# A change to a kernel

A Trainium2 kernel in raw Bass. Each change is traced through the code before it is run; then its result is given, and at the end why.

## The inputs

From the reference program:

~~~python
kernel_name = 'mk_vit_tower_d1_tok_img768_r4_ecd18a'
~~~

The reference program's inputs, by name, type and shape:

~~~text
x: float32 [2, 32, 128, 128]
L0_tok_conv_w: float32 [128, 32, 8, 8]
L0_tok_conv_b: float32 [128]
L0_tok_ln1_g: float32 [2, 128]
L0_tok_ln1_b: float32 [2, 128]
L0_tok_qkv_w: float32 [2, 128, 1536]
L0_tok_out_w: float32 [2, 512, 128]
L0_tok_out_b: float32 [2, 128]
L0_tok_ln2_g: float32 [2, 128]
L0_tok_ln2_b: float32 [2, 128]
L0_tok_ff1_w: float32 [2, 128, 512]
L0_tok_ff1_b: float32 [2, 512]
L0_tok_ff2_w: float32 [2, 512, 128]
L0_tok_ff2_b: float32 [2, 128]
L0_tok_lnf_g: float32 [128]
L0_tok_lnf_b: float32 [128]
L0_tok_head_w: float32 [128, 192]
L0_tok_head_b: float32 [192]
L0_attn_W_qkv: float32 [192, 576]
L0_attn_W_out: float32 [192, 192]
L0_attn_b_out: float32 [192]
L0_ffn_w_fc: float32 [768, 192]
L0_ffn_b_fc: float32 [768]
L0_ffn_w_proj: float32 [192, 768]
L0_ffn_b_proj: float32 [192]
L0_ffn_alpha_e: float32 [3]
L0_ffn_alpha_r: float32 [3]
~~~

## The kernel

This version passes the check below. Parts that the changes do not touch are left out, as marked.

~~~python
from contextlib import ExitStack
import numpy as np
import concourse.bass as bass
from concourse import mybir
F32 = mybir.dt.float32
F32R = mybir.dt.float32r
ALU = mybir.AluOpType
ACT = mybir.ActivationFunctionType
AX_X = mybir.AxisListType.X
P = 128
IMAGES, LAYERS = 2, 2
CHANNELS, SIDE, PATCH = 32, 128, 8
TOKENS = (SIDE // PATCH) ** 2
TILES = TOKENS // P
D = 128
KCONV = CHANNELS * PATCH * PATCH // P
# ... lines 17 to 21 left out
E = 192
EC = 96
ECH = E // EC
EA, EB = 128, 64
HG = 6
KVW = EC + HG
H3, D3 = 12, 16
HMAX = 768
HC = HMAX // P
EMBED, RATIO = (96, 144, 192), (2, 3, 4)
MIX = len(EMBED) * len(RATIO)
SEG = 48
HSEG, ESEG = HMAX // SEG, E // SEG
# ... lines 35 to 37 left out
for _name, _n in (("conv_b", 1), ("ln1_g", LAYERS), ("ln1_b", LAYERS), ("ln2_g", LAYERS), ("ln2_b", LAYERS),
                  ("ff1_b", LAYERS * FC), ("lnf_g", 1), ("lnf_b", 1), ("b_fc", HC)):
    COL[_name] = (sum(n for _, n in COL.values()), _n)
NCOL = sum(n for _, n in COL.values())
ROW, _at = {}, 0
for _name, _n in (("out_b", LAYERS * D), ("ff2_b", LAYERS * D), ("head_b", E), ("b_out", E), ("b_proj", E)):
    ROW[_name] = _at
# ... lines 45 to 54 stand in the diff
            return ctx.enter_context(nc.sbuf_tensor(name, shape, dt))
        def sem(name):
            return ctx.enter_context(nc.semaphore(name))
        def per_image(name, shape, dt=F32):
            return [sb(f"{name}{i}", shape, dt) for i in range(IMAGES)]
        def parts(name, shape):
            return sb(f"{name}_hi", shape, F32R), sb(f"{name}_lo", shape, F32R)
        small_sb = sb("small_sb", [P, P + KVW + NCOL])
        ident = small_sb[:, 0:P]
        headmask = small_sb[0:EC, P:P + KVW]
# ... lines 65 to 71 stand in the diff
        qkvw = [sb(f"qkvw{l}", [P, 3 * INNER]) for l in range(LAYERS)]
        qkw_parts = [parts(f"qkw{l}", [P, 2 * INNER]) for l in range(LAYERS)]
        ff1w_parts = [parts(f"ff1w{l}", [P, FF]) for l in range(LAYERS)]
        aqkvw = sb("aqkvw", [P, ECH, 3 * E])
        fcw = sb("fcw", [P, ECH, HMAX])
        aqkvw_parts = parts("aqkvw", [P, ECH, 3 * E])
        fcw_parts = parts("fcw", [P, ECH, HMAX])
        restw = [sb(f"restw{l}", [P, PAIRS * D + FF + FC * D]) for l in range(LAYERS)]
        rows_sb = sb("rows_sb", [P, NROW])
        mix_sb = sb("mix_sb", [MIX, HMAX + E + EB + HSEG + ESEG + 2])
# ... lines 82 to 87 left out
        ones = sb("ones", [P, E])
# ... lines 89 to 95 left out
        projb = sb("projb", [P, E])
# ... lines 97 to 104 left out
        def bias_row(name, n=0, width=D):
            at = ROW[name] + n * width
            return rows_sb[:, at:at + width]
# ... lines 108 to 111 left out
        stats = per_image("stats", [P, TILES, 9])
# ... lines 113 to 123 left out
        rksum = per_image("rksum", [P, PAIRS])
        nqmax = per_image("nqmax", [P, TILES, HEADS])
        qsum = per_image("qsum", [P, TILES, HEADS])
# ... lines 127 to 132 stand in the diff
        ykey = sb("ykey", [P, INNER])
        ctxbd = sb("ctxbd", [P, PAIRS, P])
        cw = sb("cw", [P, PAIRS, D])
        hid = sb("hid", [P, FC, TOKENS])
        spare = embed_sb[:].rearrange("p c n -> p (c n)")
# ... lines 138 to 145 left out
        hid3 = [patches1_sb[:, HC * i:HC * (i + 1), :] for i in range(IMAGES)]
# ... lines 147 to 150 left out
        qT3 = [patches1_sb[0:EC, IMAGES * HC + ECH * i:IMAGES * HC + ECH * (i + 1), :] for i in range(IMAGES)]
        attT3 = [qkvw[0][0:EC, i * ECH * TOKENS:(i + 1) * ECH * TOKENS].rearrange("p (c t) -> p c t", c=ECH)
                 for i in range(IMAGES)]
        outs_at = att_at + IMAGES * TILES * E
# ... lines 155 to 160 stand in the diff
        TURN1_BANK = [bank[4], bank[2], bank[3], bank[2]]
        TURN2_BANK = [bank[4], bank[6], bank[7], bank[4]]
        Q_BANK = [(bank[7], bank[1]), (bank[4], bank[3]), (bank[5], bank[1]), (bank[6], bank[2])]
        K_BANK = [(bank[5], bank[4]), (bank[6], bank[1]), (bank[3], bank[0]), (bank[3], bank[5])]
        KT_BANK = [(bank[2], bank[1]), (bank[0], bank[6]), (bank[4], bank[7]), (bank[5], bank[1])]
        QT_BANK = [(bank[5], bank[7]), (bank[0], bank[5]), (bank[3], bank[0]), (bank[7], bank[0])]
        ATT_BANK = [(bank[4], bank[3]), (bank[3], bank[7]), (bank[2], bank[2]), (bank[5], bank[2])]
        FF1_BANK = [(bank[4], bank[7]), (bank[0], bank[5]), (bank[4], bank[2]), (bank[5], bank[3])]
        FF2_BANK = [(bank[3], bank[0]), (bank[6], bank[4]), (bank[0], bank[7]), (bank[5], bank[4])]
        YK_BANK = [bank[4], bank[1], bank[4], bank[4]]
        CTX_BANK = [bank[7], bank[2], bank[0], bank[6]]
        CW_BANK = [bank[2], bank[6], bank[3], bank[3]]
# ... lines 173 to 176 left out
        TURN4_BANK = [bank[3], bank[5]]
        TURN4_REST_BANK = [bank[4], bank[1]]
        V3_BANK = [bank[3], bank[0]]
        CTX3_BANK = [bank[1], bank[6]]
        Q3_BANK = [bank[6], bank[3]]
        NUM3_BANK = [bank[1], bank[6]]
        AT3_BANK = [bank[5], bank[1]]
        ATT3_BANK = [bank[2], bank[7]]
        QK3_BANK = [(bank[5], bank[1]), (bank[3], bank[7])]
# ... lines 186 to 195 stand in the diff
            sem(n) for n in ("centred3", "centred_last", "coefficients_ready", "context3_done", "context3_ready", "context_block_ready_act",))
        context_block_ready_dve, context_done, context_out_done, context_scaled_ready, conv_done, denominator3_ready = (
            sem(n) for n in ("context_block_ready_dve", "context_done", "context_out_done", "context_scaled_ready", "conv_done", "denominator3_ready",))
        deviation1_ready, deviation2_ready, deviation3_ready, deviation4_ready, deviation_last_ready, fc3_done = (
            sem(n) for n in ("deviation1_ready", "deviation2_ready", "deviation3_ready", "deviation4_ready", "deviation_last_ready", "fc3_done",))
        ff1_done, ff1_weight_low, ff2_done, ff_in_high, ff_in_low, ff_in_ready = (
            sem(n) for n in ("ff1_done", "ff1_weight_low", "ff2_done", "ff_in_high", "ff_in_low", "ff_in_ready",))
        gelu3_ready, gelu_ready, h_and_proj_bias, h_mid, h_ready, head_done = (
            sem(n) for n in ("gelu3_ready", "gelu_ready", "h_and_proj_bias", "h_mid", "h_ready", "head_done",))
        head_in_ready, high3, high4, inverse3_ready, k_done, k_exp_ready = (
            sem(n) for n in ("head_in_ready", "high3", "high4", "inverse3_ready", "k_done", "k_exp_ready",))
        k_inverse_ready, k_max_ready, k_tokens_act, k_tokens_dve, k_turned, key_weight_high = (
            sem(n) for n in ("k_inverse_ready", "k_max_ready", "k_tokens_act", "k_tokens_dve", "k_turned", "key_weight_high",))
        key_weight_low0, keys_of_y_done, keys_of_y_ready_act, keys_of_y_ready_dve, last_turned, low3 = (
            sem(n) for n in ("key_weight_low0", "keys_of_y_done", "keys_of_y_ready_act", "keys_of_y_ready_dve", "last_turned", "low3",))
        low4, mean1_ready, mean2_ready, mean3_ready, mean4_ready, mean_last_ready = (
            sem(n) for n in ("low4", "mean1_ready", "mean2_ready", "mean3_ready", "mean4_ready", "mean_last_ready",))
        moments1_done, moments2_done, moments3_done, moments4_done, moments_done, moments_last_done = (
            sem(n) for n in ("moments1_done", "moments2_done", "moments3_done", "moments4_done", "moments_done", "moments_last_done",))
        normalised2, normalised4, numerators3_done, out3_done, out_ready, phi3_exp_ready = (
            sem(n) for n in ("normalised2", "normalised4", "numerators3_done", "out3_done", "out_ready", "phi3_exp_ready",))
        phi3_plus_one_ready, phi3_ready, proj3_done, proj_masks_ready, q3_columns, q3_turned = (
            sem(n) for n in ("phi3_plus_one_ready", "phi3_ready", "proj3_done", "proj_masks_ready", "q3_columns", "q3_turned",))
        q_columns_act, q_done, q_exp_ready, q_inverse_ready, q_max_ready, q_normalised = (
            sem(n) for n in ("q_columns_act", "q_done", "q_exp_ready", "q_inverse_ready", "q_max_ready", "q_normalised",))
        q_shifted, q_sum_ready, q_turned, qk3_done, query_weight_high, rest_high3 = (
            sem(n) for n in ("q_shifted", "q_sum_ready", "q_turned", "qk3_done", "query_weight_high", "rest_high3",))
        rest_high4, turned3, turned4, v3_done, v3_ready, x_and_ff2_bias = (
            sem(n) for n in ("rest_high4", "turned3", "turned4", "v3_done", "v3_ready", "x_and_ff2_bias",))
        x_mid, x_new, x_ready, xn_turned, y_high, y_low = (
# ... lines 226 to 231 stand in the diff
        @block.sync
        def _(sp):
            def load(dst, src, name):
                sp.dma_start(dst, src).then_inc(loaded[name], 16)
            def load_embed(n):
                at = slice(CONV_AT[n], CONV_AT[n + 1])
                sp.dma_start(embed_sb[:, at, :], embed0[:, at, :]).then_inc(loaded_embed[n], 16)
            def load_patches(n):
                at = slice(PATCH_AT[n], PATCH_AT[n + 1])
                sp.dma_start(patches1_sb[:, at, :], patches1[:, at, :]).then_inc(loaded_patches[n], 16)
# ... lines 242 to 260 stand in the diff
            load(restw[0][:], rest_w[0], "rest0")
            load(qkvw[1][:], qkv_w[1], "qkv1")
            load(restw[1][:], rest_w[1], "rest1")
            load(fcw[:], fc_w, "fc")
            load(projw[:], proj_w, "proj")
            load(aoutw[:], aout_w, "aout")
# ... lines 267 to 275 left out
        def _(pe):
            def warm_up(dst, n):
                for _ in range(n):
                    mm = nc.tensor.matmul(dst[:, 0:E], ones[:, 0:P], ones[:], start=True, stop=True)
                return mm
            def conv(i, first, last):
                for c in range(first, last):
                    for t in range(TILES):
# ... lines 284 to 295 stand in the diff
                return mm
            def turn3(dst, dst_rest, src):
                for t in range(TILES):
                    nc.tensor.transpose(dst[:, t * P:(t + 1) * P], src[:, t, 0:EA], ident)
                    mm = nc.tensor.transpose(dst_rest[0:EB, t * P:(t + 1) * P], src[:, t, EA:E], ident)
                return mm
            def q_high(s, t):
                l, i = divmod(s, IMAGES)
                for part in range(2):
                    mm = nc.tensor.matmul(Q_BANK[s][t][:], yT_hi[i][:, t * P:(t + 1) * P],
                                          qkw_parts[l][part][:, 0:INNER], start=(part == 0), stop=False)
                return mm
            def q_low(s, t):
                l, i = divmod(s, IMAGES)
                return nc.tensor.matmul(Q_BANK[s][t][:], yT_lo[i][:, t * P:(t + 1) * P],
                                        qkw_parts[l][0][:, 0:INNER], start=False, stop=True)
            def k_high(s, c):
                l, i = divmod(s, IMAGES)
                for part in range(2):
                    mm = nc.tensor.matmul(K_BANK[s][c // 2][:, (c % 2) * TOKENS:(c % 2 + 1) * TOKENS],
# ... lines 316 to 318 left out
            def k_low(s, c):
                l, i = divmod(s, IMAGES)
                return nc.tensor.matmul(K_BANK[s][c // 2][:, (c % 2) * TOKENS:(c % 2 + 1) * TOKENS],
                                        qkw_parts[l][0][:, INNER + c * P:INNER + (c + 1) * P], yT_lo[i][:],
                                        start=False, stop=True)
            def turn_k(s, t, half):
                for c in (2 * half, 2 * half + 1):
                    mm = nc.tensor.transpose(KT_BANK[s][t][:, c * P:(c + 1) * P], kexp[:, c, t * P:(t + 1) * P], ident)
                return mm
            def turn_q(s, t):
                for c in range(PAIRS):
                    mm = nc.tensor.transpose(QT_BANK[s][t][:, c * P:(c + 1) * P], qn[:, t, c * P:(c + 1) * P], ident)
# ... lines 331 to 334 left out
            def context(s, half):
                for p in (2 * half, 2 * half + 1):
                    at = 2 * INNER + p * P
                    mm = nc.tensor.matmul(CTX_BANK[s][:, p * P:(p + 1) * P], qkvw[s // IMAGES][:, at:at + P],
                                          ykey[:, p * P:(p + 1) * P], start=True, stop=True)
                return mm
            def context_out(s):
                for p in range(PAIRS):
                    mm = nc.tensor.matmul(CW_BANK[s][:, p * D:(p + 1) * D], ctxbd[:, p, :], outw(s // IMAGES, p),
                                          start=True, stop=True)
                return mm
            def attend(s, t, half):
                for c in (2 * half, 2 * half + 1):
                    mm = nc.tensor.matmul(ATT_BANK[s][t][:, 0:D], qT[:, t, c * P:(c + 1) * P], cw[:, c, :],
                                          start=(c == 0), stop=(c == PAIRS - 1))
                return mm
            def ff1_high(s, c):
                l, i = divmod(s, IMAGES)
                for part in range(2):
                    mm = nc.tensor.matmul(FF1_BANK[s][c // 2][:, (c % 2) * TOKENS:(c % 2 + 1) * TOKENS],
# ... lines 355 to 361 left out
            def ff2(s, c):
                for t in range(TILES):
                    mm = nc.tensor.matmul(FF2_BANK[s][t][:, 0:D], hid[:, c, t * P:(t + 1) * P],
# ... lines 365 to 371 left out
            def mix_proj_masks():
                for c in range(HC):
                    at = c * (ESEG + 1)
                    mm = nc.tensor.matmul(MIX_BANK[1][:, at:at + ESEG + 1], mask_h[:, c * P:(c + 1) * P],
# ... lines 376 to 379 left out
            def head(i, t):
                return nc.tensor.matmul(HEAD_BANK[i][:, t * E:(t + 1) * E], yT[i][:, t * P:(t + 1) * P], headw[:],
                                        start=True, stop=True)
            def rows192(dst, i, t, at, stages):
                tile = slice(t * P, (t + 1) * P)
                if "high" in stages:
                    nc.tensor.matmul(dst, yT3_hi[i][:, tile], aqkvw_parts[0][:, 0, at], start=True, stop=False)
                    mm = nc.tensor.matmul(dst, yT3_hi[i][:, tile], aqkvw_parts[1][:, 0, at], start=False, stop=False)
                if "low" in stages:
                    nc.tensor.matmul(dst, yT3_lo[i][:, tile], aqkvw_parts[0][:, 0, at], start=False, stop=False)
                    nc.tensor.matmul(dst, yT3_rest[i][:, tile], aqkvw_parts[0][:, 1, at], start=False, stop=False)
                    mm = nc.tensor.matmul(dst, yT3_rest[i][:, tile], aqkvw_parts[1][:, 1, at], start=False, stop=True)
# ... lines 392 to 398 left out
            def context3(i):
                for c in range(ECH):
                    for t in range(TILES):
                        mm = nc.tensor.matmul(CTX3_BANK[i][0:EC, c * KVW:(c + 1) * KVW],
# ... lines 403 to 405 left out
            def turn_heads(dst, src):
                for t in range(TILES):
                    for c in range(ECH):
                        at = c * TOKENS + t * P
                        mm = nc.tensor.transpose(dst[0:EC, at:at + P], src[:, t, c * EC:(c + 1) * EC], ident)
                return mm
            def numerators3(i):
                for t in range(TILES):
                    for c in range(ECH):
                        at = (t * ECH + c) * KVW
                        mm = nc.tensor.matmul(NUM3_BANK[i][:, at:at + KVW], qT3[i][:, c, t * P:(t + 1) * P],
                                              kv3[i][:, c, :], start=True, stop=True)
                return mm
            def attend3(i, t):
                for c in range(ECH):
                    mm = nc.tensor.matmul(ATT3_BANK[i][:, t * E:(t + 1) * E], attT3[i][:, c, t * P:(t + 1) * P],
# ... lines 422 to 432 left out
                return nc.tensor.matmul(PROJ3_BANK[i][t][:, 0:E], hid3[i][:, c, t * P:(t + 1) * P], projw[:, c, :],
                                        start=(c == 0), stop=(c == HC - 1))
            pe.wait_ge(consts_set, 1)
# ... lines 436 to 481 stand in the diff
            pe.wait_ge(q_normalised, 1)
            turn_q(0, 0).then_inc(q_turned, 1)
            pe.wait_ge(k_tokens_dve, 1)
# ... lines 485 to 487 left out
            pe.wait_ge(y_ready, 4)
# ... lines 489 to 493 left out
            pe.wait_ge(loaded["v0"], 16)
            context(0, 0).then_inc(context_done, 1)
            pe.wait_ge(y_low, 2)
            k_low(1, 0).then_inc(k_done, 1)
            k_high(1, 1)
            k_high(1, 2)
            k_low(1, 1).then_inc(k_done, 1)
            k_low(1, 2).then_inc(k_done, 1)
# ... lines 502 to 504 left out
            k_low(1, 3).then_inc(k_done, 1)
            q_high(1, 0)
            q_low(1, 0).then_inc(q_done, 1)
            q_high(1, 1)
            q_low(1, 1).then_inc(q_done, 1)
            pe.wait_ge(context_block_ready_act, 1)
            pe.wait_ge(context_block_ready_dve, 1)
            pe.wait_ge(loaded["rest0"], 16)
            context_out(0).then_inc(context_out_done, 1)
            pe.wait_ge(q_normalised, 2)
# ... lines 515 to 517 left out
            pe.wait_ge(k_exp_ready, 8)
# ... lines 519 to 836 left out
        def _(dve):
# ... lines 838 to 841 left out
            def mean_and_variance(i, t, of):
                return nc.vector.bn_aggr(mv[i][:, t, :], of[i][:, t, :])
# ... lines 844 to 867 left out
            def qk_low_part(l, half):
                at = slice(half * INNER, (half + 1) * INNER)
                return low_part(qkw_parts[l][1][:, at], qkvw[l][:, at], qkw_parts[l][0][:, at])
# ... lines 871 to 877 left out
            def q_max(s, t):
                return nc.vector.tensor_reduce(nqmax[s % IMAGES][:, t, :], by_head(Q_BANK[s][t][:]), AX_X, ALU.max,
                                               negate=True)
# ... lines 881 to 890 left out
            def evict(dst, src):
                return nc.vector.tensor_copy(dst, src)
# ... lines 893 to 948 left out
            nc.vector.memset(ones[:], 1.0).then_inc(consts_set, 1)
            nc.vector.memset(minus_half[:], -0.5).then_inc(consts_set, 1)
            for i in range(IMAGES):
                nc.vector.memset(stats[i][:, :, 6:8], 0.0).then_inc(consts_set, 1)
                nc.vector.memset(stats[i][:, :, 8:9], D * EPS_LN).then_inc(consts_set, 1)
# ... lines 954 to 957 left out
            nc.vector.memset(aqkvw_parts[1][EB:P, 1, :].bitcast(F32), 0.0).then_inc(consts_set, 1)
            nc.vector.memset(fcw_parts[1][EB:P, 1, :].bitcast(F32), 0.0).then_inc(consts_set, 1)
            dve.wait_ge(conv_done, 1)
            moments(0, 0, CONV_BANK[0][0][:, 0:D]).then_inc(moments_done, 1)
            dve.wait_ge(consts_set, 15)
            dve.wait_ge(moments_done, 1)
# ... lines 964 to 993 stand in the diff
            dve.wait_ge(consts_set, 1)
            dve.wait_ge(loaded["mix"], 16)
            mixing_coefficients().then_inc(coefficients_ready, 1)
            dve.wait_ge(q_max_ready, 2)
# ... lines 998 to 1001 left out
            q_inverse_sum(0, 0).then_inc(q_inverse_ready, 1)
            dve.wait_ge(conv_done, 3)
            moments(1, 0, CONV_BANK[1][0][:, 0:D]).then_inc(moments_done, 1)
            dve.wait_ge(k_turned, 2)
            evict(ktok[:, 0, :], KT_BANK[0][0][:]).then_inc(k_tokens_dve, 1)
            dve.wait_ge(moments_done, 3)
            mean_and_variance(1, 0, stats).then_inc(mean1_ready, 1)
            dve.wait_ge(mean1_ready, 3)
            dve.wait_ge(x_ready, 3)
            centre_and_gain(1, 0).then_inc(centred1, 1)
            dve.wait_ge(conv_done, 4)
            moments(1, 1, CONV_BANK[1][1][:, 0:D]).then_inc(moments_done, 1)
            widen_offset()
            dve.wait_ge(moments_done, 4)
            mean_and_variance(1, 1, stats).then_inc(mean1_ready, 1)
            dve.wait_ge(x_ready, 4)
            dve.wait_ge(mean1_ready, 4)
            centre_and_gain(1, 1).then_inc(centred1, 1)
            dve.wait_ge(deviation1_ready, 2)
            scale_and_offset(1, 0).then_inc(y_ready, 1)
            dve.wait_ge(centred1, 4)
            scale_and_offset(1, 1).then_inc(y_ready, 1)
# ... lines 1024 to 1058 left out
            q_inverse_sum(1, 1).then_inc(q_inverse_ready, 1)
            add_attention(0, 0).then_inc(x_mid, 1)
            dve.wait_ge(attention_done, 4)
            add_attention(0, 1).then_inc(x_mid, 1)
            dve.wait_ge(x_mid, 1)
            moments(0, 0, x[0][:, 0, :]).then_inc(moments2_done, 1)
            dve.wait_ge(x_mid, 2)
            moments(0, 1, x[0][:, 1, :]).then_inc(moments2_done, 1)
            dve.wait_ge(moments2_done, 1)
            mean_and_variance(0, 0, stats).then_inc(mean2_ready, 1)
            dve.wait_ge(moments2_done, 2)
            mean_and_variance(0, 1, stats).then_inc(mean2_ready, 1)
# ... lines 1071 to 1076 left out
            normalise(0, 0, x, D).then_inc(normalised2, 1)
            normalise(0, 1, x, D).then_inc(normalised2, 1)
# ... lines 1079 to 1081 left out
            add_attention(1, 0).then_inc(x_mid, 1)
            dve.wait_ge(x_mid, 3)
            moments(1, 0, x[1][:, 0, :]).then_inc(moments2_done, 1)
            dve.wait_ge(attention_done, 8)
            add_attention(1, 1).then_inc(x_mid, 1)
            dve.wait_ge(moments2_done, 3)
            mean_and_variance(1, 0, stats).then_inc(mean2_ready, 1)
            dve.wait_ge(x_mid, 4)
            moments(1, 1, x[1][:, 1, :]).then_inc(moments2_done, 1)
            dve.wait_ge(moments2_done, 4)
            mean_and_variance(1, 1, stats).then_inc(mean2_ready, 1)
            dve.wait_ge(deviation2_ready, 2)
            normalise(1, 0, x, D).then_inc(normalised2, 1)
            normalise(1, 1, x, D).then_inc(normalised2, 1)
# ... lines 1096 to 1101 stand in the diff
            moments(0, 0, x[0][:, 0, :]).then_inc(moments1_done, 1)
            dve.wait_ge(x_new, 2)
            moments(0, 1, x[0][:, 1, :]).then_inc(moments1_done, 1)
            dve.wait_ge(moments1_done, 1)
            mean_and_variance(0, 0, stats).then_inc(mean1_ready, 1)
            dve.wait_ge(moments1_done, 2)
            mean_and_variance(0, 1, stats).then_inc(mean1_ready, 1)
            dve.wait_ge(mean1_ready, 5)
            centre_and_gain(2, 0).then_inc(centred1, 1)
            dve.wait_ge(deviation1_ready, 3)
            dve.wait_ge(centred1, 5)
            scale_and_offset(2, 0).then_inc(y_ready, 1)
            centre_and_gain(2, 1).then_inc(centred1, 1)
            dve.wait_ge(centred1, 6)
            scale_and_offset(2, 1).then_inc(y_ready, 1)
# ... lines 1117 to 1122 stand in the diff
            moments(1, 0, x[1][:, 0, :]).then_inc(moments1_done, 1)
            dve.wait_ge(x_new, 4)
            moments(1, 1, x[1][:, 1, :]).then_inc(moments1_done, 1)
            dve.wait_ge(moments1_done, 3)
            mean_and_variance(1, 0, stats).then_inc(mean1_ready, 1)
            dve.wait_ge(moments1_done, 4)
            mean_and_variance(1, 1, stats).then_inc(mean1_ready, 1)
            dve.wait_ge(mean1_ready, 7)
            centre_and_gain(3, 0).then_inc(centred1, 1)
            dve.wait_ge(k_done, 10)
            k_max(2, 0).then_inc(k_max_ready, 1)
            dve.wait_ge(mean1_ready, 8)
            centre_and_gain(3, 1).then_inc(centred1, 1)
            dve.wait_ge(deviation1_ready, 4)
            dve.wait_ge(centred1, 7)
            scale_and_offset(3, 0).then_inc(y_ready, 1)
            dve.wait_ge(centred1, 8)
            scale_and_offset(3, 1).then_inc(y_ready, 1)
            dve.wait_ge(k_done, 12)
            k_max(2, 1).then_inc(k_max_ready, 1)
            q_max(2, 0).then_inc(q_max_ready, 1)
            dve.wait_ge(y_high, 4)
            low_part(yT_lo[1][:], TURN1_BANK[3][:, 0:TOKENS], yT_hi[1][:]).then_inc(y_low, 1)
            dve.wait_ge(q_max_ready, 5)
            q_shift(2, 0).then_inc(q_shifted, 1)
            dve.wait_ge(k_done, 14)
            k_max(3, 0).then_inc(k_max_ready, 1)
            q_max(2, 1).then_inc(q_max_ready, 1)
            dve.wait_ge(k_turned, 10)
            evict(ktok[:, 0, :], KT_BANK[2][0][:]).then_inc(k_tokens_dve, 1)
            dve.wait_ge(k_done, 16)
# ... lines 1154 to 1156 left out
            dve.wait_ge(q_max_ready, 6)
            q_shift(2, 1).then_inc(q_shifted, 1)
            dve.wait_ge(q_sum_ready, 5)
            q_inverse_sum(2, 0).then_inc(q_inverse_ready, 1)
# ... lines 1161 to 1380 left out
        def _(act):
            def evict(dst, src):
                return nc.scalar.activation(dst, src, ACT.Copy)
# ... lines 1384 to 1387 left out
            def k_exp(s, c):
                i = s % IMAGES
                return nc.scalar.activation(kexp[:, c, :], K_BANK[s][c // 2][:, (c % 2) * TOKENS:(c % 2 + 1) * TOKENS],
                                            ACT.Exp, bias=nkmax[i][:, c:c + 1], accum_out=ksum[i][:, c:c + 1])
# ... lines 1392 to 1411 left out
            def phi3_plus_one(i, t):
                return nc.scalar.activation(qk3p[i][:, t, :], QK3_BANK[i][t][:, 0:2 * E], ACT.Identity,
                                            bias=ones[:, 0:1], scale=rstd[i][:, t:t + 1])
            def v3_to_sbuf(i, t):
                return nc.scalar.activation(v3[i][:, t, :, 0:EC],
                                            V3_BANK[i][:, t * E:(t + 1) * E].rearrange("p (n e) -> p n e", e=EC),
                                            ACT.Copy, scale=rstd[i][:, t:t + 1])
# ... lines 1419 to 1424 stand in the diff
            evict(x[0][:, 1, :], CONV_BANK[0][1][:, 0:D]).then_inc(x_ready, 1)
            act.wait_ge(loaded["qkv0k"], 16)
            evict(qkw_parts[0][0][:, INNER:2 * INNER], qkvw[0][:, INNER:2 * INNER]).then_inc(key_weight_high, 1)
            act.wait_ge(loaded["qkv0q"], 16)
# ... lines 1429 to 1451 stand in the diff
            evict(yT_hi[1][:], TURN1_BANK[1][:, 0:TOKENS]).then_inc(y_high, 1)
            act.wait_ge(keys_of_y_ready_dve, 1)
            evict(ykey[:, 256:512], YK_BANK[0][:, 256:512]).then_inc(keys_of_y_ready_act, 1)
            act.wait_ge(loaded["qkv1"], 16)
            evict(qkw_parts[1][0][:, INNER:2 * INNER], qkvw[1][:, INNER:2 * INNER]).then_inc(key_weight_high, 1)
            evict(qkw_parts[1][0][:, 0:INNER], qkvw[1][:, 0:INNER]).then_inc(query_weight_high, 1)
            act.wait_ge(k_max_ready, 3)
            k_exp(1, 0).then_inc(k_exp_ready, 1)
            k_exp(1, 1).then_inc(k_exp_ready, 1)
# ... lines 1461 to 1465 left out
            k_exp(1, 2).then_inc(k_exp_ready, 1)
            k_exp(1, 3).then_inc(k_exp_ready, 1)
# ... lines 1468 to 1476 left out
            evict(ktok[:, 1, :], KT_BANK[1][1][:]).then_inc(k_tokens_act, 1)
# ... lines 1478 to 1482 left out
            act.wait_ge(loaded["rest1"], 16)
# ... lines 1484 to 1637 left out
        def _(pool):
# ... lines 1639 to 1642 left out
            def qk_low_part(l, half):
                at = slice(half * INNER, (half + 1) * INNER)
                return low_part(qkw_parts[l][1][:, at], qkvw[l][:, at], qkw_parts[l][0][:, at])
            def add_row(i, row):
                return nc.gpsimd.tensor_tensor(xb[i][:], x[i][:], row.unsqueeze(1).to_broadcast([P, TILES, D]),
                                               ALU.add)
            def add_row3(i, row):
                return nc.gpsimd.tensor_tensor(hb[i][:], h[i][:], row.unsqueeze(1).to_broadcast([P, TILES, E]),
                                               ALU.add)
            def normalise_q(s, t):
                return nc.gpsimd.tensor_tensor(
                    qn[:, t, :].rearrange("p (h d) -> p h d", h=HEADS), q[:, t, :].rearrange("p (h d) -> p h d", h=HEADS),
                    rqsum[s % IMAGES][:, t, :].unsqueeze(2).to_broadcast([P, HEADS, DH]), ALU.mult)
# ... lines 1656 to 1659 left out
            def mix_fc(c):
                view = fcw[:, c, :].rearrange("p (s n) -> p s n", n=SEG)
                return nc.gpsimd.tensor_tensor(view, view, fc_mix[:, c, :].unsqueeze(2).to_broadcast([P, HSEG, SEG]),
                                               ALU.mult)
            def mix_proj():
                for c in range(HC):
                    view = projw[:, c, :].rearrange("p (s n) -> p s n", n=SEG)
                    last = nc.gpsimd.tensor_tensor(view, view,
                                                   proj_mix[:, c, 0:ESEG].unsqueeze(2).to_broadcast([P, ESEG, SEG]),
                                                   ALU.mult)
                return last
# ... lines 1671 to 1683 stand in the diff
            pool.wait_ge(query_weight_high, 2)
            qk_low_part(1, 0)
            qk_low_part(1, 1)
            low_part(aqkvw_parts[1][:, 0, :], aqkvw[:, 0, :], aqkvw_parts[0][:, 0, :])
            pool.wait_ge(loaded["fc"], 16)
            mix_fc(0)
            add_row(1, bias_row("out_b", 0))
            pool.wait_ge(q_inverse_ready, 3)
            normalise_q(1, 0).then_inc(q_normalised, 1)
            pool.wait_ge(q_inverse_ready, 4)
# ... lines 1694 to 1713 stand in the diff
            pool.wait_ge(q_inverse_ready, 5)
            normalise_q(2, 0).then_inc(q_normalised, 1)
            add_row(0, bias_row("out_b", 1))
            pool.wait_ge(q_inverse_ready, 6)
            normalise_q(2, 1).then_inc(q_normalised, 1)
            low_part(ff1w_parts[1][1][:], ff1w(1), ff1w_parts[1][0][:]).then_inc(ff1_weight_low, 1)
            mix_biases()
            add_row(1, bias_row("out_b", 1))
            pool.wait_ge(q_inverse_ready, 7)
            normalise_q(3, 0).then_inc(q_normalised, 1)
            pool.wait_ge(q_inverse_ready, 8)
            normalise_q(3, 1).then_inc(q_normalised, 1)
# ... lines 1726 to 1729 left out
            add_row(0, bias_row("ff2_b", 1)).then_inc(x_and_ff2_bias, 1)
# ... lines 1731 to 1736 left out
            add_row(1, bias_row("ff2_b", 1)).then_inc(x_and_ff2_bias, 1)
# ... lines 1738 to 1740 left out
            add_row3(0, bias_row("b_out", 0, E))
            pool.wait_ge(mean_last_ready, 4)
            inverse_deviation(1).then_inc(deviation_last_ready, 1)
            pool.wait_ge(mean3_ready, 4)
            inverse_deviation(1).then_inc(deviation3_ready, 1)
            low_part(fcw_parts[1][:, 0, :], fcw[:, 0, :], fcw_parts[0][:, 0, :])
# ... lines 1747 to 1755 stand in the diff
def _rows192(w):
    return np.stack([w[0:EA], np.concatenate([w[EA:E], w[EA:E]])], axis=1)
def kernel(**inputs):
    import concourse.bacc as bacc
    from concourse.bass_utils import run_bass_kernel_spmd
    a = {k: np.asarray(v) for k, v in inputs.items()}
    T = "L0_tok_"
# ... lines 1763 to 1766 left out
    embed0 = _chunks(np.concatenate([convT, xt[0]], axis=1), P)
    patches1 = _chunks(xt[1], P)
    cols = [a[T + "conv_b"][None]]
    cols += [a[T + n] for n in ("ln1_g", "ln1_b", "ln2_g", "ln2_b")]
    cols += [a[T + "ff1_b"].reshape(LAYERS * FC, P), a[T + "lnf_g"][None], a[T + "lnf_b"][None],
             a["L0_ffn_b_fc"].reshape(HC, P)]
    headmask = np.zeros((P, KVW), np.float32)
    headmask[:EC, :EC] = np.kron(np.eye(HG, dtype=np.float32), np.ones((D3, D3), np.float32))
# ... lines 1775 to 1781 stand in the diff
                            _chunks(a[T + "ff2_w"][l], P).reshape(P, -1)], axis=1) for l in range(LAYERS)]
    mask_h = np.array([[u < r * e for u in range(HMAX)] for e in EMBED for r in RATIO], np.float32)
    mask_e = np.array([[u < e for u in range(E)] for e in EMBED for r in RATIO], np.float32)
# ... lines 1785 to 1791 stand in the diff
        "head_w": a[T + "head_w"], "aqkv_w": _rows192(a["L0_attn_W_qkv"]),
        "aout_w": _chunks(a["L0_attn_W_out"], EC),
    }
    host = {k: np.ascontiguousarray(v) for k, v in host.items()}
# ... lines 1796 to 1798 left out
    build(nc, out=out, **args)
# ... lines 1800 to 1802 left out
~~~

## The check

Each version is built for the chip and then run in the instruction-level simulator with its race detector on. The run must end, and the outputs must be finite and agree with the reference within bounds. A version can fail by a data race, a semaphore race, a deadlock, NaN or inf, wrong values, a read of memory that it has not written, or a refusal by the build. The simulator fills memory that was never written with NaN and refuses most reads of bytes that still belong to an earlier tile.

## Change 1, to the kernel above

~~~diff
--- before.py
+++ after.py
@@ -45,10 +45,9 @@
     _at += _n
 NROW = _at
 GROW = 2 * D
-CONV_AT = (0, 1, 2, 4, 6, 8, 10, 12, 14, 15, KCONV)
+CONV_AT = (0, 1, 4, 6, 8, 10, 12, 14, KCONV)
 PATCH_AT = (0, 4, 8, KCONV)
-CONV_PIECES = len(CONV_AT) - 1
-def build(nc, small, convb, norm_rows0, norm_rows1, embed0, patches1, qkv_w, rest_w, rows, mix, fc_w, proj_w,
+def build(nc, small, first_row, norm_rows1, embed0, patches1, qkv_w, rest_w, rows, mix, fc_w, proj_w,
           head_w, aqkv_w, aout_w, out):
     with ExitStack() as ctx:
         def sb(name, shape, dt=F32):
@@ -65,7 +64,6 @@
         def col(name, n=0):
             at = P + KVW + COL[name][0] + n
             return small_sb[:, at:at + 1]
-        convb_sb = sb("convb_sb", [1, D])
         norm_rows_sb = [sb(f"norm_rows_sb{l}", [P, GROW]) for l in range(LAYERS)]
         embed_sb = sb("embed_sb", [P, KCONV, D + TOKENS])
         patches1_sb = sb("patches1_sb", [P, KCONV, TOKENS])
@@ -127,6 +125,7 @@
         rqsum = per_image("rqsum", [P, TILES, HEADS])
         kexp = sb("kexp", [P, PAIRS, TOKENS])
         ktok = sb("ktok", [P, TILES, INNER])
+        first_row_sb = ktok[0:1, 0, 0:D + GROW]
         q = sb("q", [P, TILES, INNER])
         qn = sb("qn", [P, TILES, INNER])
         qT = sb("qT", [P, TILES, INNER])
@@ -155,6 +154,7 @@
         outs = [spare[:, outs_at + i * TILES * E:outs_at + (i + 1) * TILES * E].rearrange("p (t n) -> p t n", t=TILES)
                 for i in range(IMAGES)]
         bank = [ctx.enter_context(nc.psum_tensor(f"bank{i}", [P, 512], F32)) for i in range(8)]
+        FIRST_ROWS_BANK = bank[2]
         HROW_BANK = bank[6]
         CONV_BANK = [(bank[1], bank[5]), (bank[3], bank[6])]
         MIX_BANK = [bank[7], bank[0]]
@@ -186,10 +186,9 @@
         PROJ3_BANK = [(bank[0], bank[3]), (bank[4], bank[5])]
         FC3_BANK = [(bank[3], bank[2], bank[6]), (bank[5], bank[0], bank[0])]
         loaded = {n: sem(f"loaded_{n}") for n in (
-            "aout", "aqkv", "cb", "fc", "head", "mix", "proj", "qkv0k", "qkv0q", "qkv1", "rest0", "rest1",
-            "rg", "rows", "small", "v0")}
-        loaded_embed = [sem(f"loaded_embed{n}") for n in range(CONV_PIECES)]
-        loaded_patches = [sem(f"loaded_patches{n}") for n in range(len(PATCH_AT) - 1)]
+            "aout", "aqkv", "first_row", "fc", "head",
+            "mix", "proj", "qkv0k", "qkv0q", "qkv1", "rest0", "rest1",
+            "rows", "small", "v0")}
         aqkv_weight_high, attention3_columns, attention3_ready, attention3_turned, attention_done, centred1 = (
             sem(n) for n in ("aqkv_weight_high", "attention3_columns", "attention3_ready", "attention3_turned", "attention_done", "centred1",))
         centred3, centred_last, coefficients_ready, context3_done, context3_ready, context_block_ready_act = (
@@ -226,6 +225,10 @@
             sem(n) for n in ("x_mid", "x_new", "x_ready", "xn_turned", "y_high", "y_low",))
         y_ready, y_turned = (
             sem(n) for n in ("y_ready", "y_turned",))
+        loaded_embed = [sem(f"loaded_embed{n}") for n in range(len(CONV_AT) - 1)]
+        loaded_patches = [sem(f"loaded_patches{n}") for n in range(len(PATCH_AT) - 1)]
+        first_rows_done, first_rows_ready, query_weight_low0 = (
+            sem(n) for n in ("first_rows_done", "first_rows_ready", "query_weight_low0"))
         consts_set = sem("consts_set")
         stored = sem("stored")
         block = ctx.enter_context(nc.Block())
@@ -242,19 +245,18 @@
             def store(i, t):
                 sp.dma_start(out[i, :, t, :], outs[i][:, t, :]).then_inc(stored, 16)
             load_embed(0)
-            load(convb_sb[:], convb, "cb")
-            for n in range(1, CONV_PIECES):
+            load(first_row_sb, first_row, "first_row")
+            for n in range(1, len(CONV_AT) - 1):
                 load_embed(n)
+            load_patches(0)
             load(qkvw[0][:, INNER:2 * INNER], qkv_w[0][:, INNER:2 * INNER], "qkv0k")
-            load(norm_rows_sb[0][:], norm_rows0.to_broadcast([P, GROW]), "rg")
             load(small_sb[:], small, "small")
-            load_patches(0)
             load(qkvw[0][:, 0:INNER], qkv_w[0][:, 0:INNER], "qkv0q")
             load_patches(1)
-            load_patches(2)
+            load(mix_sb[:], mix, "mix")
             load(headw[:], head_w, "head")
             load(aqkvw[:], aqkv_w, "aqkv")
-            load(mix_sb[:], mix, "mix")
+            load_patches(2)
             load(norm_rows_sb[1][:], norm_rows1.to_broadcast([P, GROW]), "rows")
             load(rows_sb[:], rows.to_broadcast([P, NROW]), "rows")
             load(qkvw[0][:, 2 * INNER:], qkv_w[0][:, 2 * INNER:], "v0")
@@ -284,12 +286,21 @@
                         left = (embed_sb[:, c, D + t * P:D + (t + 1) * P] if i == 0
                                 else patches1_sb[:, c, t * P:(t + 1) * P])
                         mm = nc.tensor.matmul(CONV_BANK[i][t][:, 0:D], left, embed_sb[:, c, 0:D],
-                                              start=(c == 0), stop=(c == KCONV - 1))
-                        if c == KCONV - 1:
-                            mm.then_inc(conv_done, 1)
+                                              start=(c == 0), stop=False)
+                return mm
+            def conv_last(i, t):
+                c = KCONV - 1
+                left = (embed_sb[:, c, D + t * P:D + (t + 1) * P] if i == 0
+                        else patches1_sb[:, c, t * P:(t + 1) * P])
+                return nc.tensor.matmul(CONV_BANK[i][t][:, 0:D], left, embed_sb[:, c, 0:D], start=False, stop=True)
             def conv_bias(i):
                 for t in range(TILES):
-                    nc.tensor.matmul(CONV_BANK[i][t][:, 0:D], ones[0:1, 0:P], convb_sb[:], start=False, stop=False)
+                    mm = nc.tensor.matmul(CONV_BANK[i][t][:, 0:D], ones[0:1, 0:P], first_row_sb[:, 0:D],
+                                          start=False, stop=False)
+                return mm
+            def first_norm_rows():
+                return nc.tensor.matmul(FIRST_ROWS_BANK[:, 0:GROW], ones[0:1, 0:P], first_row_sb[:, D:D + GROW],
+                                        start=True, stop=True)
             def turn(dst, src):
                 for t in range(TILES):
                     mm = nc.tensor.transpose(dst[:, t * P:(t + 1) * P], src[:, t, 0:D], ident)
@@ -436,46 +447,66 @@
             warm_up(bank[0], 4)
             pe.wait_ge(loaded_embed[0], 16)
             conv(0, 0, 1)
-            pe.wait_ge(loaded["cb"], 16)
+            warm_up(bank[0], 2)
+            pe.wait_ge(loaded_embed[1], 16)
+            conv(0, 1, 4)
+            pe.wait_ge(loaded["first_row"], 16)
             conv_bias(0)
-            for n in range(1, CONV_PIECES):
-                pe.wait_ge(loaded_embed[n], 16)
-                conv(0, CONV_AT[n], CONV_AT[n + 1])
+            first_norm_rows().then_inc(first_rows_done, 1)
+            pe.wait_ge(loaded_embed[2], 16)
+            conv(0, 4, 6)
+            pe.wait_ge(loaded_embed[3], 16)
+            conv(0, 6, 8)
+            pe.wait_ge(loaded_embed[4], 16)
+            conv(0, 8, 10)
+            pe.wait_ge(loaded_embed[5], 16)
+            conv(0, 10, 12)
+            pe.wait_ge(loaded_embed[6], 16)
+            conv(0, 12, 14)
+            pe.wait_ge(loaded_embed[7], 16)
+            conv(0, 14, 15)
+            conv_last(0, 0).then_inc(conv_done, 1)
+            conv_last(0, 1).then_inc(conv_done, 1)
             pe.wait_ge(loaded_patches[0], 16)
-            conv(1, 0, 1)
+            conv(1, 0, 2)
             conv_bias(1)
-            conv(1, 1, 3)
+            conv(1, 2, 4)
             pe.wait_ge(y_ready, 2)
             pe.wait_ge(loaded["small"], 16)
             turn(TURN1_BANK[0], y[0]).then_inc(y_turned, 1)
-            conv(1, 3, 4)
             pe.wait_ge(y_high, 1)
             pe.wait_ge(key_weight_low0, 1)
             k_high(0, 0)
             pe.wait_ge(y_low, 1)
             k_low(0, 0).then_inc(k_done, 1)
             pe.wait_ge(consts_set, 15)
-            q_high(0, 0)
             k_high(0, 1)
-            q_low(0, 0).then_inc(q_done, 1)
+            k_low(0, 1).then_inc(k_done, 1)
+            pe.wait_ge(loaded_patches[1], 16)
+            conv(1, 4, 6)
             k_high(0, 2)
-            k_low(0, 1).then_inc(k_done, 1)
-            q_high(0, 1)
-            q_low(0, 1).then_inc(q_done, 1)
             k_low(0, 2).then_inc(k_done, 1)
             k_high(0, 3)
             k_low(0, 3).then_inc(k_done, 1)
-            pe.wait_ge(loaded_patches[1], 16)
-            conv(1, 4, 8)
+            pe.wait_ge(query_weight_low0, 1)
+            q_high(0, 0)
+            q_low(0, 0).then_inc(q_done, 1)
+            q_high(0, 1)
+            q_low(0, 1).then_inc(q_done, 1)
+            conv(1, 6, 8)
+            pe.wait_ge(loaded_patches[2], 16)
+            conv(1, 8, 10)
+            conv(1, 10, 12)
             pe.wait_ge(k_exp_ready, 2)
             turn_k(0, 0, 0).then_inc(k_turned, 1)
-            pe.wait_ge(loaded_patches[2], 16)
-            conv(1, 8, 12)
+            conv(1, 12, 14)
+            conv(1, 14, 15)
+            conv_last(1, 0).then_inc(conv_done, 1)
             pe.wait_ge(k_exp_ready, 4)
             turn_k(0, 0, 1).then_inc(k_turned, 1)
-            conv(1, 12, KCONV)
             pe.wait_ge(coefficients_ready, 1)
             mix_fc_masks()
+            conv_last(1, 1).then_inc(conv_done, 1)
             pe.wait_ge(q_shifted, 2)
             turn_k(0, 1, 0).then_inc(k_turned, 1)
             turn_k(0, 1, 1).then_inc(k_turned, 1)
@@ -964,30 +995,31 @@
             mean_and_variance(0, 0, stats).then_inc(mean1_ready, 1)
             dve.wait_ge(conv_done, 2)
             moments(0, 1, CONV_BANK[0][1][:, 0:D]).then_inc(moments_done, 1)
+            dve.wait_ge(moments_done, 2)
+            mean_and_variance(0, 1, stats).then_inc(mean1_ready, 1)
             dve.wait_ge(mean1_ready, 1)
             dve.wait_ge(x_ready, 1)
-            dve.wait_ge(loaded["rg"], 16)
+            dve.wait_ge(first_rows_ready, 1)
             centre_and_gain(0, 0).then_inc(centred1, 1)
-            dve.wait_ge(moments_done, 2)
-            mean_and_variance(0, 1, stats).then_inc(mean1_ready, 1)
             dve.wait_ge(mean1_ready, 2)
             dve.wait_ge(x_ready, 2)
             centre_and_gain(0, 1).then_inc(centred1, 1)
-            dve.wait_ge(key_weight_high, 1)
-            qk_low_part(0, 1).then_inc(key_weight_low0, 1)
             dve.wait_ge(deviation1_ready, 1)
+            dve.wait_ge(centred1, 1)
             scale_and_offset(0, 0).then_inc(y_ready, 1)
             dve.wait_ge(centred1, 2)
             scale_and_offset(0, 1).then_inc(y_ready, 1)
-            dve.wait_ge(query_weight_high, 1)
-            qk_low_part(0, 0)
+            dve.wait_ge(key_weight_high, 1)
+            qk_low_part(0, 1).then_inc(key_weight_low0, 1)
             dve.wait_ge(y_high, 1)
             low_part(yT_lo[0][:], TURN1_BANK[0][:, 0:TOKENS], yT_hi[0][:]).then_inc(y_low, 1)
             dve.wait_ge(k_done, 2)
             k_max(0, 0).then_inc(k_max_ready, 1)
-            q_max(0, 0).then_inc(q_max_ready, 1)
             dve.wait_ge(k_done, 4)
             k_max(0, 1).then_inc(k_max_ready, 1)
+            dve.wait_ge(q_done, 1)
+            q_max(0, 0).then_inc(q_max_ready, 1)
+            dve.wait_ge(q_done, 2)
             q_max(0, 1).then_inc(q_max_ready, 1)
             dve.wait_ge(q_max_ready, 1)
             q_shift(0, 0).then_inc(q_shifted, 1)
@@ -1096,6 +1128,7 @@
             dve.wait_ge(xn_turned, 2)
             affine_high_part(1).then_inc(ff_in_high, 1)
             dve.wait_ge(ff2_done, 4)
+            dve.wait_ge(x_and_ff2_bias, 1)
             add_ff(0, 0).then_inc(x_new, 1)
             add_ff(0, 1).then_inc(x_new, 1)
             dve.wait_ge(x_new, 1)
@@ -1117,6 +1150,7 @@
             dve.wait_ge(y_high, 3)
             low_part(yT_lo[0][:], TURN1_BANK[2][:, 0:TOKENS], yT_hi[0][:]).then_inc(y_low, 1)
             dve.wait_ge(ff2_done, 8)
+            dve.wait_ge(x_and_ff2_bias, 2)
             add_ff(1, 0).then_inc(x_new, 1)
             add_ff(1, 1).then_inc(x_new, 1)
             dve.wait_ge(x_new, 3)
@@ -1419,6 +1453,8 @@
             def gelu3(i, c):
                 src = FC3_BANK[i][c // 2][:, (c % 2) * TOKENS:(c % 2 + 1) * TOKENS]
                 return nc.scalar.activation(hid3[i][:, c, :], src, ACT.Gelu_apprx_tanh, bias=fcb[:, c:c + 1])
+            act.wait_ge(first_rows_done, 1)
+            evict(norm_rows_sb[0][:], FIRST_ROWS_BANK[:, 0:GROW]).then_inc(first_rows_ready, 1)
             act.wait_ge(moments_done, 1)
             evict(x[0][:, 0, :], CONV_BANK[0][0][:, 0:D]).then_inc(x_ready, 1)
             act.wait_ge(moments_done, 2)
@@ -1429,23 +1465,23 @@
             evict(qkw_parts[0][0][:, 0:INNER], qkvw[0][:, 0:INNER]).then_inc(query_weight_high, 1)
             act.wait_ge(y_turned, 1)
             evict(yT_hi[0][:], TURN1_BANK[0][:, 0:TOKENS]).then_inc(y_high, 1)
-            act.wait_ge(loaded["aqkv"], 16)
-            evict(aqkvw_parts[0][:, 1, :], aqkvw[:, 1, :]).then_inc(aqkv_weight_high, 1)
             act.wait_ge(k_max_ready, 1)
             k_exp(0, 0).then_inc(k_exp_ready, 1)
-            evict(aqkvw_parts[0][:, 0, :], aqkvw[:, 0, :]).then_inc(aqkv_weight_high, 1)
             k_exp(0, 1).then_inc(k_exp_ready, 1)
             act.wait_ge(k_max_ready, 2)
             k_exp(0, 2).then_inc(k_exp_ready, 1)
+            k_exp(0, 3).then_inc(k_exp_ready, 1)
             act.wait_ge(q_shifted, 1)
             q_exp(0, 0).then_inc(q_exp_ready, 1)
-            k_exp(0, 3).then_inc(k_exp_ready, 1)
+            act.wait_ge(loaded["aqkv"], 16)
+            evict(aqkvw_parts[0][:, 1, :], aqkvw[:, 1, :]).then_inc(aqkv_weight_high, 1)
             act.wait_ge(moments_done, 3)
             evict(x[1][:, 0, :], CONV_BANK[1][0][:, 0:D]).then_inc(x_ready, 1)
             q_exp(0, 1).then_inc(q_exp_ready, 1)
             act.wait_ge(k_turned, 4)
             evict(ktok[:, 1, :], KT_BANK[0][1][:]).then_inc(k_tokens_act, 1)
             copy_fc_masks()
+            evict(aqkvw_parts[0][:, 0, :], aqkvw[:, 0, :]).then_inc(aqkv_weight_high, 1)
             act.wait_ge(moments_done, 4)
             evict(x[1][:, 1, :], CONV_BANK[1][1][:, 0:D]).then_inc(x_ready, 1)
             act.wait_ge(y_turned, 2)
@@ -1671,13 +1707,16 @@
             pool.wait_ge(consts_set, 15)
             pool.wait_ge(mean1_ready, 2)
             inverse_deviation(0).then_inc(deviation1_ready, 1)
+            pool.wait_ge(query_weight_high, 1)
+            qk_low_part(0, 0).then_inc(query_weight_low0, 1)
+            pool.wait_ge(q_inverse_ready, 1)
+            normalise_q(0, 0).then_inc(q_normalised, 1)
             pool.wait_ge(aqkv_weight_high, 1)
             low_part(aqkvw_parts[1][0:EB, 1, :], aqkvw[0:EB, 1, :], aqkvw_parts[0][0:EB, 1, :])
-            pool.wait_ge(q_inverse_ready, 1)
-            normalise_q(0, 0).then_inc(q_normalised, 1)
             pool.wait_ge(mean1_ready, 4)
             inverse_deviation(1).then_inc(deviation1_ready, 1)
             pool.wait_ge(loaded["rows"], 32)
+            pool.wait_ge(y_ready, 4)
             add_row(0, bias_row("out_b", 0))
             pool.wait_ge(q_inverse_ready, 2)
             normalise_q(0, 1).then_inc(q_normalised, 1)
@@ -1694,20 +1733,22 @@
             normalise_q(1, 1).then_inc(q_normalised, 1)
             pool.wait_ge(mean2_ready, 2)
             inverse_deviation(0).then_inc(deviation2_ready, 1)
-            add_row(0, bias_row("ff2_b", 0)).then_inc(x_and_ff2_bias, 1)
+            pool.wait_ge(normalised2, 2)
             low_part(ff1w_parts[0][1][:], ff1w(0), ff1w_parts[0][0][:]).then_inc(ff1_weight_low, 1)
             pool.wait_ge(ff_in_ready, 1)
             low_part(yT_lo[0][:], yT[0][:], yT_hi[0][:]).then_inc(ff_in_low, 1)
-            pool.wait_ge(x_mid, 4)
-            add_row(1, bias_row("ff2_b", 0)).then_inc(x_and_ff2_bias, 1)
+            add_row(0, bias_row("ff2_b", 0)).then_inc(x_and_ff2_bias, 1)
             pool.wait_ge(mean2_ready, 4)
             inverse_deviation(1).then_inc(deviation2_ready, 1)
+            pool.wait_ge(normalised2, 4)
+            add_row(1, bias_row("ff2_b", 0)).then_inc(x_and_ff2_bias, 1)
             pool.wait_ge(ff_in_ready, 2)
             low_part(yT_lo[1][:], yT[1][:], yT_hi[1][:]).then_inc(ff_in_low, 1)
             pool.wait_ge(mean1_ready, 6)
             inverse_deviation(0).then_inc(deviation1_ready, 1)
             pool.wait_ge(mean1_ready, 8)
             inverse_deviation(1).then_inc(deviation1_ready, 1)
+            pool.wait_ge(y_ready, 8)
             mix_fc(1)
             pool.wait_ge(loaded["proj"], 16)
             mix_proj()
@@ -1747,9 +1788,11 @@
             add_row3(1, bias_row("b_out", 0, E))
             pool.wait_ge(mean4_ready, 2)
             inverse_deviation(0).then_inc(deviation4_ready, 1)
+            pool.wait_ge(normalised4, 2)
+            add_row3(0, projb[:]).then_inc(h_and_proj_bias, 1)
             pool.wait_ge(mean4_ready, 4)
             inverse_deviation(1).then_inc(deviation4_ready, 1)
-            add_row3(0, projb[:]).then_inc(h_and_proj_bias, 1)
+            pool.wait_ge(normalised4, 4)
             add_row3(1, projb[:]).then_inc(h_and_proj_bias, 1)
 def _chunks(w, rows):
     return np.ascontiguousarray(w.reshape(w.shape[0] // rows, rows, w.shape[1]).transpose(1, 0, 2))
@@ -1775,7 +1818,7 @@
     headmask[:EC, EC:] = np.kron(np.eye(HG, dtype=np.float32), np.ones((D3, 1), np.float32))
     small = np.concatenate([np.eye(P, dtype=np.float32), headmask, np.concatenate(cols).T], axis=1)
     norm_rows = [np.concatenate([a[T + "ln1_g"][l], a[T + "ln1_b"][l]])[None] for l in range(LAYERS)]
-    convb = a[T + "conv_b"][None]
+    first_row = np.concatenate([a[T + "conv_b"][None], norm_rows[0]], axis=1)
     rows = np.concatenate([a[T + "out_b"].reshape(-1), a[T + "ff2_b"].reshape(-1), a[T + "head_b"],
                            a["L0_attn_b_out"], a["L0_ffn_b_proj"]])[None]
     rest = [np.concatenate([_chunks(a[T + "out_w"][l], P).reshape(P, -1), a[T + "ff1_w"][l],
@@ -1785,7 +1828,7 @@
     alpha_e = np.repeat(a["L0_ffn_alpha_e"], len(RATIO))[:, None]
     alpha_r = np.tile(a["L0_ffn_alpha_r"], len(EMBED))[:, None]
     host = {
-        "small": small, "convb": convb, "norm_rows0": norm_rows[0], "norm_rows1": norm_rows[1], "embed0": embed0, "patches1": patches1,
+        "small": small, "first_row": first_row, "norm_rows1": norm_rows[1], "embed0": embed0, "patches1": patches1,
         "qkv_w": a[T + "qkv_w"], "rest_w": np.stack(rest), "rows": rows,
         "mix": np.concatenate([mask_h, mask_e, mask_e[:, EA:], mask_h[:, ::SEG], mask_e[:, ::SEG], alpha_e, alpha_r], axis=1),
         "fc_w": _rows192(a["L0_ffn_w_fc"].T), "proj_w": _chunks(a["L0_ffn_w_proj"].T, P),
~~~

### Trace

1. Diff, in order.
 - `CONV_AT` goes to 8 pieces and `first_row` replaces convb and norm_rows0.
 - `convb_sb` is dropped. `first_row_sb` aliases `ktok[0:1, 0, 0:384]`.
 - `FIRST_ROWS_BANK = bank[2]`.
 - Semaphores: cb and rg go; first_row, `first_rows_done`, `first_rows_ready` and `query_weight_low0` arrive.
 - SP load order changes.
 - PE: `conv` no longer stops or increments; `conv_last` does. `first_norm_rows` is new, and the opening sequence is reordered over banks 0 to 7.
 - DVE: opening order changes, `q_done` waits are added, the query low part leaves, and `x_and_ff2_bias` waits 1 and 2 are added.
 - ACT: `norm_rows_sb[0]` is evicted first, and the aqkv evictions move.
 - Pool: the query low part arrives, waits on `y_ready`, `normalised2` and `normalised4` are added, and `add_row` calls move.
 - Host: concatenation and argument dictionary.

2. Piece counts. KCONV = 32*64/128 = 16. The pieces are 0:1, 1:4, 4:6, 6:8, 8:10, 10:12, 12:14, 14:16, with semaphores 0..7. PE waits 0, conv c=0; waits 1, c=1..3; waits 4, c=8,9; waits 7, c=14, then `conv_last` c=15 for both tiles. For image 1, patches0 covers c 0..3, patches1 covers 4..7 and patches2 covers 8..15. The calls are (0,2), (2,4), (4,6), (6,8), (8,10), (10,12), (12,14), (14,15) and last. Each c occurs once, after its load. `conv_done` reaches 1, 2, 3, 4 in PE order.

3. Accumulation. c=0 has start=True, and both bias calls follow it with start=False. CONV_BANK uses banks 1, 5, 3, 6; the interleaved matmuls use banks 0, 2, 4, 5, 7, 1. Does any hit an open conv bank? Image 0's banks 1 and 5 are finished before `k_high(0,0)` (bank 5) and `q_high(0,1)` (bank 1). Image 1's banks 3 and 6 are hit by none of K_BANK[0], Q_BANK[0], KT_BANK[0] or MIX_BANK[0]=bank 7. The extra `warm_up(bank[0], 2)` touches a bank with no reader yet.

4. The `ktok` alias. Is the row overwritten while still needed? Its last reader is `conv_bias(1)` on PE, ahead of `turn_k(0, 0, 0)`. DVE writes `ktok[:, 0, :]` only after `dve.wait_ge(k_turned, 2)`. The Trainium skill's TensorE page says matmuls start and complete in program order, so the reads are over. ACT writes only `ktok[:, 1, :]`. The DMA write precedes the reads through `loaded["first_row"]`. Width 384 fits INNER, which ykey's 256:512 slice shows to be at least 512. Host shape is [1, 128+256], which matches.

5. First norm rows. The K=1 fp32 matmul of ones against the row writes bank 2 columns 0:256 and increments `first_rows_done`. ACT waits, copies to SBUF and increments `first_rows_ready`; DVE waits before `centre_and_gain(0, 0)`. The next writer of bank 2 is `turn_k(0,0,0)`, behind `k_exp_ready` 2, which follows that eviction on ACT. Also `y_ready` 2 lies behind `first_rows_ready`. Operands are legal: SBUF in, PSUM out, fp32.

6. Bank reuse at the start. `k_high(0,0)` writes bank 5, CONV_BANK[0][1]. ACT read it before `x_ready` 2 and DVE at `moments(0,1)`; PE waits `y_ready` 2, issued after DVE's `x_ready` 2 wait. `k_high(0,2)` writes bank 4 over TURN1_BANK[0]; its readers finish at `y_high` 1 and `y_low` 1, both waited. `k_max(0,0)` reads bank 5 after `k_done` 2, when PE has left it; `k_max(0,1)` reads bank 4 after 4. `q_max` reads bank 7 after `q_done` 1 and bank 1 after `q_done` 2. While ACT reads bank 5 in `k_exp(0,0)`, DVE is on banks 4, 7 or 1; ACT's bank 4 reads wait `k_max_ready` 2. `mix_fc_masks` writes bank 7 after `coefficients_ready`, which stands after `q_max(0,0)` and `q_shift(0,0)` on DVE. `turn_k(0,1)` writes bank 1 after `q_shifted` 2. No collision.

7. Query low part. Its writer is now Pool: `pool.wait_ge(query_weight_high, 1)`, then `.then_inc(query_weight_low0, 1)`. PE waits it before `q_high(0, 0)`. DVE and Pool write different halves of `qkw_parts[0][1]`. All operands are SBUF, legal for GpSimd. Could Pool be stuck in front? `mean1_ready` 2 comes from DVE before any PE query work, and ACT issues `query_weight_high` before its `y_turned` wait. No cycle.

8. Opening cycle check. ACT `k_exp` 0..3 need `k_max_ready` 2; DVE needs `k_done` 4, which needs no query. `q_exp(0,0)` needs `q_shifted` 1, then aqkv. `moments_done` 3 needs `conv_done` 3, and PE reaches that with `k_exp_ready` 2. `k_turned` 4 needs `coefficients_ready` and `q_shifted` 2, both DVE before its `conv_done` 3 wait as far as printed. `conv_done` 4 precedes `turn_k(0,1)`. This closes.

9. aqkv. Pool's first low part waits `aqkv_weight_high` 1, the [:,1,:] copy as before. The [:,0,:] copy is later, but Pool reads it after `query_weight_high` 2, which ACT increments after that copy. Ordered.

10. Pool wait `y_ready` 4. DVE reaches it needing `deviation1_ready` 2, given just before, and `x_ready` 4. Pool's next signal after that wait is `q_normalised` 2, which nothing printed ahead of `y_ready` 4 needs. Likewise `y_ready` 8: between it and `q_normalised` 5 there is no increment, and `q_inverse_ready` 5 already comes after `y_ready` 8 on DVE. `deviation1_ready` 4 stands before. No cycle.

11. Bias rows. Does moving `add_row(0, ff2_b)` behind the `ff_in_low` increment expose `x[0]` and `xb[0]`? PE could finish ff2 without it, then `add_ff` would rewrite x. The added `dve.wait_ge(x_and_ff2_bias, 1)` closes it; for image 1 the wait for 2 does. Removed `x_mid` 4 is covered by `mean2_ready` 4. For cycles: `normalised2` 2 needs `deviation2_ready` 1, already given, and `normalised2` 4 needs `deviation2_ready` 2, given immediately before. `add_attention` had finished with xb before mean2.

12. Final bias. `normalised4` 2 and 4 follow the matching `deviation4_ready` increments. The DVE lines that increment `normalised4` are left out; the wait for `deviation4_ready` 1 is satisfied first, and nothing printed contradicts two increments per image.

13. Weighing. No fault followed from the printed lines. The riskiest new access is the first row living in `ktok`, closed by `dve.wait_ge(k_turned, 2)`; next is the moved ff2 bias, closed by the new `x_and_ff2_bias` waits. The remaining doubt is the unprinted `normalised4` producer. The forecast is a pass.

Verdict before the run: it passes the check (chance of passing: 87 in 100).

### Result

The version passed the check. It also gave the right result on a Trainium2 chip.

## Why change 1 passed

A near version failed with a data race:

~~~text
RaceCondition: Single-core race (core 0)
READ(xg0) without proper synchronization with prior op WRITE(xg0) which is DVE instruction #20, but this READ is only synchronized with DVE instructions through #19.
Prior Instruction I-854 : DVE TensorScalarPtr wait:S[first_rows_ready]>=1 out=[dt.float32@xg0_set:[[256, 128], [1, 128]]] in=[dt.float32@x0_set:[[256, 128], [1, 128]], dt.float32@mv0_set:[[4, 128], [1, 1]], dt.float32@norm_rows_sb0_set:[[256, 128], [1, 128]]] op0=AluOpType.subtract reverse0=False op1=AluOpType.mult reverse1=False apply_transpose=False is_tensor_scalar_addr=False is_scalar_tensor_tensor=True is_tensor_tensor_scan=False negate_second_output=False  update:S[centred1]++1
[cut]
~~~

From that version to this one:

~~~diff
--- before.py
+++ after.py
@@ -1006,4 +1006,5 @@
             centre_and_gain(0, 1).then_inc(centred1, 1)
             dve.wait_ge(deviation1_ready, 1)
+            dve.wait_ge(centred1, 1)
             scale_and_offset(0, 0).then_inc(y_ready, 1)
             dve.wait_ge(centred1, 2)
~~~

The change moves `mean_and_variance(0, 1, stats)` ahead of `centre_and_gain(0, 0)` on the Vector queue. In the kernel before the change it stood after it. There `dve.wait_ge(deviation1_ready, 1)` also ordered `centre_and_gain(0, 0)`: Pool gives that increment only after `pool.wait_ge(mean1_ready, 2)`, and the second `mean1_ready` increment came from a Vector instruction behind the centring.

After the move, that chain reaches back only to the second `mean_and_variance`. `scale_and_offset(0, 0)` therefore needs its own wait on the centring, and `dve.wait_ge(centred1, 1)` supplies it.

The near version lacks exactly that line. Its message names the write of `xg0` by Vector instruction #20, which waits on `first_rows_ready` and updates `centred1`, so it is `centre_and_gain(0, 0)`. The read is ordered only through #19, likely the moved `mean_and_variance(0, 1, stats)`. The reader is not named, but is likely `scale_and_offset(0, 0)`, since the added wait stands directly before it.

The rule comes from the message, and the Trainium skill's VectorE page agrees: the DRAIN does not make a same-engine read-after-write safe. That page also measured that one intervening Vector op removes the stale read, and `centre_and_gain(0, 1)` intervenes here, so harm on a chip from the near version is not run and unclear.

The trace in hindsight. The outcome was right, but the trace never examined the deciding place. Of this move on the Vector engine step 1 says only "opening order changes", and no later step asks what orders `centre_and_gain(0, 0)` before `scale_and_offset(0, 0)`. Step 13 named the `ktok` row as the riskiest access; the near run points to `xg0` instead.

Steps 2 to 7 and 11 do close the piece counts, the `ktok` alias, bank reuse, the query low part and the ff2 bias, mostly from printed lines; the body of `mix_fc_masks` and the second `q_shifted` increment, on which steps 3 and 6 lean, are left out. Step 8 leans on "as far as printed", and step 12 on left-out lines for the producer of `normalised4`. The pass settles, in the simulator and in the reported chip run, that neither hangs.

To carry over. When an instruction whose increment feeds a cross-engine wait moves ahead of another write on its own Vector queue, check whether that wait was also what ordered the write before its same-engine reader, and look for a direct wait on the write.
